# A change to a kernel

A Trainium2 kernel in raw Bass. Each change is traced through the code before it is run; then its result is given, and at the end why.

## The kernel

This version passes the check below. Parts that the changes do not touch are left out, as marked.

~~~python
from contextlib import ExitStack
import concourse.bass as bass
from concourse import mybir
ALU = mybir.AluOpType
ACT = mybir.ActivationFunctionType
AX_X = mybir.AxisListType.X
F32 = mybir.dt.float32
BF16 = mybir.dt.bfloat16
I32 = mybir.dt.int32
DVE_ENGINE = mybir.EngineType.DVE
PE_ENGINE = mybir.EngineType.PE
ACT_ENGINE = mybir.EngineType.Activation
P = 128
TILES = 4
GE = TILES * P
SG = 4
SE = SG * GE
W = 64
EPS = 1e-5
NEWTON = 3
NEWTON_START = 0x5f375a86
RSTD_STEPS = 3 + 3 * NEWTON
BT = 4
XCH = 2
RING = 4
PAIR = 2
PE2 = PAIR * GE
EF_LAG, MSG_LAG, H_LAG, SUM_LAG, ADD_LAG, SUPER_LAG = 1, 2, 3, 3, 4, 6
RAW, RAW_BEFORE = 8, 4
ORDER = [0, 2, 1, 3]
SRC_AT, DST_AT = 7, 15
def gnn_kernel(nc, x, src, dst, edge_attr, edge_weight, We1, be1, We2, be2, Wt, bt, Wn1, bn1, Wn2, bn2, out):
    N, C = x.shape
    E, F = edge_attr.shape
    SUPERS = 1 + E // SE
    G = SUPERS * SG
    SHARED = SUPERS * SE - E
    PAIRS = G // PAIR
    BODY = 4
    SLOTS = PAIR * BODY
    TURNS = SUPERS // 2
    SPAN_TABLES = 4
    SUFFIX_STEPS = next(n for n in range(16) if 1 << n >= SUPERS)
    STEPS = PAIRS + SUPER_LAG - 1
    ROWS = [P, G - P]
    BN = BT * P
    FULL = N // BN
    LAST = N - FULL * BN
    BLOCKS = [(P, BT)] * FULL + [(LAST, 1)]
    CHUNKS = FULL // XCH
    JOBS = BLOCKS + [(P, BT)] * RAW_BEFORE
    ZERO = -(-(N + W) // len(BLOCKS))
    assert C == P and F == 64 and E % SE and SUPERS % 2 == 0 and P < G <= 2 * P
    assert FULL % XCH == 0 and 0 < LAST <= P and 0 < SHARED <= GE
    assert TILES * C == BT * C and BT * C == BN and RAW == 2 * SG == SLOTS and RAW_BEFORE == SG
    table = nc.dram_tensor("node_table", (N, C), F32).ap()
    spans_dram = nc.dram_tensor("spans_dram", (G, 2), I32).ap()
    with ExitStack() as ctx:
        def sb(name, shape, dt=F32):
            return ctx.enter_context(nc.sbuf_tensor(name, shape, dt))
        def psum(name, shape):
            return ctx.enter_context(nc.psum_tensor(name, shape, F32))
        def sem(name):
            return ctx.enter_context(nc.semaphore(name))
# ... lines 65 to 72 left out
        bn2_all = sb("bn2_all", [P, C])
        x_sb = sb("x_sb", [P, len(BLOCKS), BT * C])
        staged_own = sb("staged_own", [P, 3, BT * C])
        raw_own = sb("raw_own", [P, RAW - RAW_BEFORE, GE])
        acc = sb("acc", [P, 2, N + W])
        sums, counts = acc[:, 0, :], acc[:, 1, :]
        zero_c = sb("zero_c", [P, 1])
        src_rows = sb("src_rows", [P, 2, GE], I32)
        dst_rows = sb("dst_rows", [P, 2, GE], I32)
        span_f = sb("span_f", [P, 2, 2])
        span_i = sb("span_i", [P, 2, 2], I32)
        src_e = sb("src_e", [P, G, TILES], I32)
        raw_e = sb("raw_e", [P, RAW, TILES], I32)
        dst_e = sb("dst_e", [P, G, TILES])
        dst_more = sb("dst_more", [P, TILES])
        spans = sb("spans", [1, G, 2], I32)
        widths = sb("widths", [1, G])
        widest = sb("widest", [1, SUPERS], I32)
        widest_all = sb("widest_all", [1, 1], I32)
        least_from = sb("least_from", [1, 2, 2 * SUPERS])
        lowest = sb("lowest", [1, SUPERS], I32)
        ea = [sb(f"ea{i}", [P, SG, TILES * F]) for i in range(2)]
        ew = [sb(f"ew{i}", [P, SG, GE]) for i in range(2)]
        eaT = sb("eaT", [P, 2, PAIR * 2 * P])
        h1 = sb("h1", [P, 2, PE2])
        tw = sb("tw", [P, 2, PE2])
        efw = sb("efw", [P, 2, PE2])
        gathered = sb("gathered", [P, SLOTS, GE])
        h = sb("h", [P, SLOTS, GE])
        onehot = sb("onehot", [P, 2, PAIR * TILES, W])
# ... lines 103 to 106 left out
        table_sb = ([h1[:, b // 2, b % 2 * GE:(b % 2 + 1) * GE] for b in range(RING)] + [tw[:, 0, 0:GE]]
                    + [gathered[:, b, :] for b in range(SLOTS)])
        raw_rows = ([h[:, SLOTS - RAW_BEFORE + g, :] for g in range(RAW_BEFORE)]
                    + [raw_own[:, g, :] for g in range(RAW - RAW_BEFORE)])
# ... lines 111 to 127 left out
        raw_xT = onehot[:, 1, :, :].rearrange("p t w -> p (t w)")
        wn1_in, weights_in, late_in, src_in, dst_in = (
            sem(n) for n in ("wn1_in", "weights_in", "late_in", "src_in", "dst_in"))
        x_in = [sem(f"x_in{i}") for i in range(CHUNKS + 1)]
        table_out = [sem(f"table_out{i}") for i in range(3)]
        span_out, spans_in = sem("span_out"), sem("spans_in")
        ea_in = [sem(f"ea_in{i}") for i in range(2)]
        ew_in = [sem(f"ew_in{i}") for i in range(2)]
        raw_e_in = [sem(f"raw_e_in{i}") for i in range(3)]
        raw_in = [sem(f"raw_in{i}") for i in range(RAW)]
        gather_in = [sem(f"gather_in{i}") for i in range(BODY)]
        last_gather_in = [sem(f"last_gather_in{i}") for i in range(1 + TILES)]
        y_out = sem("y_out")
        ident_ready, zero_ready, window_ids_ready, tables_zero = (
            sem(n) for n in ("ident_ready", "zero_ready", "window_ids_ready", "tables_zero"))
        xT_ps, xT_ready, table_ps, table_ready = (sem(n) for n in ("xT_ps", "xT_ready", "table_ps", "table_ready"))
        raw_xT_ps, raw_xT_ready, raw_ps, raw_ready = (
            sem(n) for n in ("raw_xT_ps", "raw_xT_ready", "raw_ps", "raw_ready"))
        src_cast, dst_cast, dst_moved = sem("src_cast"), sem("dst_cast"), sem("dst_moved")
        dst_shifted = sem("dst_shifted")
        src_ps, dst_ps, src_e_ready, dst_e_ready = (
            sem(n) for n in ("src_ps", "dst_ps", "src_e_ready", "dst_e_ready"))
        span_found, span_ready, spans_ready = (sem(n) for n in ("span_found", "span_ready", "spans_ready"))
        eaT_ps, eaT_ready, h1_ps, h1_ready, tw_ready = (
            sem(n) for n in ("eaT_ps", "eaT_ready", "h1_ps", "h1_ready", "tw_ready"))
        ef_ps, efw_ready, msg_ps, pre_ready, h_ready = (
            sem(n) for n in ("ef_ps", "efw_ready", "msg_ps", "pre_ready", "h_ready"))
        onehot_ready, hits_ready, last_counted = (sem(n) for n in ("onehot_ready", "hits_ready", "last_counted"))
        sum_ps, sums_ready, acc_added, y_copied = (
            sem(n) for n in ("sum_ps", "sums_ready", "acc_added", "y_copied"))
        last_pre, last_h = sem("last_pre"), sem("last_h")
        more_first, more_onehot, more_moved, more_hits, more_counted, more_sum, more_added = (
            sem(n) for n in ("more_first", "more_onehot", "more_moved", "more_hits", "more_counted", "more_sum",
                             "more_added"))
        staged, lowest_step, mean_var_ready = sem("staged"), sem("lowest_step"), sem("mean_var_ready")
# ... lines 163 to 167 left out
            def __init__(self, name, rows, n, at, free, bank, sums, counts, y, x_at):
                self.rows, self.bank, self.sums, self.counts, self.y, self.x_at = rows, bank, sums, counts, y, x_at
                self.at = at
                self.stats = sb(f"{name}_stats", [rows, n, 6])
                self.y_ps, self.y_ready, self.stats_ready, self.moments_ready = (
                    sem(f"{name}_{what}") for what in ("y_ps", "y_ready", "stats_ready", "moments_ready"))
                self.rstd_step, self.shift_ready, self.y_done = (
                    sem(f"{name}_{what}") for what in ("rstd_step", "shift_ready", "y_done"))
                self.free = free
        def tiled(a):
            return a.rearrange("p (t c) -> p t c", c=C)
# ... lines 179 to 184 left out
        def by_block(a):
            return a[0:FULL * BN].rearrange("(b p t) c -> p b (t c)", p=P, t=BT), a[FULL * BN:N]
        x_blocks, x_last = by_block(x)
        out_blocks, out_last = by_block(out)
        table_blocks, table_last = by_block(table)
        def wait(eng, semaphore, value):
            if not (isinstance(value, int) and value <= 0):
                eng.wait_ge(semaphore, value)
        def wait_table(eng):
            for r, n in enumerate((RING, RING, len(BLOCKS) - 2 * RING)):
                eng.wait_ge(table_out[r], 16 * n)
        def live(i, k, lag):
            return not isinstance(i, int) or 0 <= i * BODY + k - lag < PAIRS
        def upto(n):
            return min(n, PAIRS) if isinstance(n, int) else n
        def super_at(i, k):
            return i * 2 + (k - SUPER_LAG) // 2
        def super_live(i, k):
            return k % 2 == 0 and (not isinstance(i, int) or 0 <= super_at(i, k) < SUPERS)
        def super_place(k):
            return (k - SUPER_LAG) * PAIR % SLOTS
        checked = {}
        def straight_line(eng, step, finish):
            for s in range(STEPS):
                if s == BODY:
                    eng.wait_ge(spans_ready, SPAN_TABLES)
                    eng.nop(nofuse=True)
                step(s // BODY, s % BODY)
                finish(s // BODY, s % BODY)
        def main_loop(eng, engine, step, finish, end, held):
            checked[engine] = False
            for k in range(BODY):
                step(0, k)
            before = dict(held)
            eng.wait_ge(spans_ready, SPAN_TABLES)
            eng.nop(nofuse=True)
            most = nc.values_load(widest_all[0:1, 0:1], engines=(engine,), min_val=0, max_val=N - 1)
            with eng.If(most < W):
                for s in range(BODY, STEPS):
                    step(s // BODY, s % BODY)
                    finish(s // BODY, s % BODY)
                eng.nop(nofuse=True)
                end()
            with eng.Else():
                checked[engine] = True
                held.clear()
                held.update(before)
                for k in range(BODY):
                    step(1, k)
                    finish(1, k)
                held.clear()
                with eng.Fori(2, TURNS) as i:
                    for k in range(BODY):
                        step(i, k)
                        finish(i, k)
                held.clear()
                for s in range(PAIRS, STEPS):
                    step(s // BODY, s % BODY)
                    finish(s // BODY, s % BODY)
                eng.nop(nofuse=True)
                end()
        STAGE, TILE, Y, SCALE, ROWS_AT = 0, 1, 3, 0, 1
        def count_blocks(eng, name):
            blocks = eng.alloc_register(name)
            eng.reg_mov(blocks, 0)
            return blocks
        def lowest_of(engine, i):
            return nc.values_load(lowest[0:1, bass.ds(i * 2 - 2, 1)], engines=(engine,), min_val=0, max_val=N - 1)
        def finish_one(eng, blocks, low, work, last):
            b = eng.snap(blocks, min_val=0, max_val=FULL)
            with eng.If(low - b * BN >= BN):
                work(eng.snap(blocks, min_val=0, max_val=FULL - 1))
                if last:
                    eng.reg_add(blocks, blocks, 1)
        def widest_of(engine, m):
            return nc.values_load(widest[0:1, bass.ds(m, 1)], engines=(engine,), min_val=0, max_val=N - 1)
        def span_of(engine, g):
            return (nc.values_load(spans[0:1, bass.ds(g, 1), 0], engines=(engine,), min_val=0, max_val=N - 1),
                    nc.values_load(spans[0:1, bass.ds(g, 1), 1], engines=(engine,), min_val=0, max_val=N - 1))
        def least_of(engine, g):
            return nc.values_load_multi_w_load_instructions(
                spans[0:1, bass.ds(g, PAIR), 0], engines=(engine,), min_val=0, max_val=N - 1,
                skip_runtime_bounds_check_because="the least of the group's nodes, which the inputs bound")[1]
        def by_group(a):
            return [a[E - SE:E].rearrange("(g e) -> g e", e=GE),
                    a[0:(P - SG) * GE].rearrange("(g e) -> g e", e=GE),
                    a[(P - SG) * GE:(G - SG) * GE].rearrange("(g e) -> g e", e=GE)]
        col, row = "(c a) -> c a", "(a c) -> a c"
# ... lines 273 to 279 left out
        N_WEIGHTS = len(loads_act) + len(loads_sp)
        @block.sync
        def _(sp):
            def load_x(c):
                sp.dma_start(x_sb[:, c * XCH:(c + 1) * XCH, :],
                             x_blocks[:, c * XCH:(c + 1) * XCH, :]).then_inc(x_in[c], 16)
            def load_rows(tile, a, landed):
                last, first, second = by_group(a)
                for to, of in ((tile[0:SG, 0, :], last), (tile[SG:P, 0, :], first), (tile[0:ROWS[1], 1, :], second)):
                    sp.dma_start(to, of).then_inc(landed, 16)
            def load_edges(slot, start):
                sp.dma_start(ea[slot][:, :, :],
                             edge_attr[bass.ds(start, SE), :].rearrange("(g p j) f -> p g (j f)", p=P, j=TILES))\
                    .then_inc(ea_in[slot], 16)
            def load_weights_of(slot, start):
                sp.dma_start(ew[slot][:, :, :].rearrange("p g e -> p (g e)"),
                             edge_weight[bass.ds(start, SE)].rearrange("(a e) -> a e", a=1).to_broadcast([P, SE]))\
                    .then_inc(ew_in[slot], 16)
            def load_raw_e(n, a, b):
                part = src[E - SE:E] if a < SG else src[0:SE]
                sp.dma_start(raw_e[:, a:b, :], part.rearrange("(g p j) -> p g j", p=P, j=TILES)
                             [:, a % SG:(b - 1) % SG + 1, :]).then_inc(raw_e_in[n], 16)
            load_raw_e(0, 0, 2)
            for c in range(CHUNKS):
                load_x(c)
                if c == 1:
                    load_raw_e(1, 2, 4)
                if c == 3:
                    load_raw_e(2, 4, 8)
                    load_rows(src_rows, src, src_in)
            sp.dma_start(x_sb[0:LAST, FULL, 0:C], x_last).then_inc(x_in[CHUNKS], 16)
            load_rows(dst_rows, dst, dst_in)
            for to, of in loads_sp:
                sp.dma_start(to, of).then_inc(weights_in, 16)
            for b, (rows, n) in enumerate(BLOCKS):
                sp.wait_ge(table_ready, b + 1)
                sp.dma_start(table_blocks[:, b, :] if b < FULL else table_last,
                             table_sb[b][0:rows, 0:n * C]).then_inc(table_out[min(b // RING, 2)], 16)
                if b == RING:
                    load_edges(0, E - SE)
            load_weights_of(0, E - SE)
            sp.wait_ge(span_ready, 2)
            for r in range(2):
                sp.dma_start(spans_dram[r * P:r * P + ROWS[r], :], span_i[0:ROWS[r], r, :]).then_inc(span_out, 16)
            load_edges(1, 0)
            sp.wait_ge(span_out, 32)
            sp.dma_start(spans[:, :, :], spans_dram.rearrange("(a g) k -> a g k", a=1)).then_inc(spans_in, 16)
            for to, of in loads_late:
                sp.dma_start(to, of).then_inc(late_in, 16)
            load_weights_of(1, 0)
            for m in range(2, SUPERS):
                sp.wait_ge(eaT_ps, (m - 1) * 2)
                load_edges(m % 2, (m - 1) * SE)
                sp.wait_ge(tw_ready, (m - 1) * 2)
                load_weights_of(m % 2, (m - 1) * SE)
            sp.wait_ge(last.y_done, 1)
            sp.dma_start(out_last, x_sb[0:LAST, FULL, 0:C]).then_inc(y_out, 16)
        @block.gpsimd
        def _(pool):
            pool.memset(ident[:, :], 0.0).then_inc(ident_ready, 1)
            pool.wait_ge(ident_ready, 1)
            pool.affine_select(out=ident[:, :], in_=ident[:, :], compare_op=ALU.not_equal, fill=1.0,
                               base=0, pattern=[[-1, P]], channel_multiplier=1).then_inc(ident_ready, 1)
            pool.iota(window_ids[:, :], pattern=[[1, W]], base=0, channel_multiplier=0,
                      allow_small_or_imprecise_dtypes=True).then_inc(window_ids_ready, 1)
            pool.memset(zero_c[:, :], 0.0).then_inc(zero_ready, 1)
            def gather_rows(to, rows, index, landed):
                pool.indirect_dma_start(to, None, rows, bass.IndirectOffsetOnAxis(index, 0)).then_inc(landed, 16)
            for g in range(RAW):
                if g % 2 == 0 and g <= SG:
                    pool.wait_ge(raw_e_in[g // 2], 16)
                for t in range(TILES):
                    gather_rows(raw_rows[g][:, t * C:(t + 1) * C], x, raw_e[:, g, ORDER[t]:ORDER[t] + 1], raw_in[g])
            pool.wait_ge(src_e_ready, 2)
            wait_table(pool)
            for p in range(RAW // PAIR, PAIRS):
                if p >= RAW // PAIR + BODY:
                    pool.wait_ge(pre_ready, p - (BODY - 1))
                    pool.nop(nofuse=True)
                for q in range(PAIR):
                    for t in range(TILES):
                        if p < PAIRS - 1:
                            landed = gather_in[p % BODY]
                        else:
                            landed = last_gather_in[0 if q == 0 else 1 + t]
                        gather_rows(gathered[:, p % BODY * PAIR + q, t * C:(t + 1) * C], table,
                                    src_e[:, p * PAIR + q, t:t + 1], landed)
        @block.scalar
        def _(act):
            for to, of in loads_first:
                act.dma_start(to, of).then_inc(wn1_in, 16)
            for to, of in loads_act:
                act.dma_start(to, of).then_inc(weights_in, 16)
            act.wait_ge(zero_ready, 1)
            nc.scalar.activation(shift[:, 0:1], zero_c[:, :], ACT.Sigmoid).then_inc(full.y_done, 1)
            def zero_counts(b):
                at = slice(b * ZERO, min(N + W, (b + 1) * ZERO))
                nc.scalar.activation(counts[:, at], zero_c[:, :].to_broadcast([P, at.stop - at.start]), ACT.Copy)\
                    .then_inc(tables_zero, 1)
            for b, (rows, n) in enumerate(JOBS):
                act.wait_ge(xT_ps, b + 1)
                wait(act, table_ps, b - (RING - 1))
                nc.scalar.activation(xT[:, b % RING, 0:n, 0:rows],
                                     xT_banks[b % 2].rearrange("p (t n) -> p t n", t=BT)[:, 0:n, 0:rows],
                                     ACT.Copy).then_inc(xT_ready, 1)
                if b < len(BLOCKS):
                    zero_counts(b)
            for b in range(2):
# ... lines 388 to 393 left out
            def copy_sums(g, k):
                if g < PAIRS - 1:
                    act.wait_ge(sum_ps, g + 1)
                    nc.scalar.activation(found[:, k % BODY, :, 0, :], pair_sums, ACT.Copy).then_inc(sums_ready, 1)
                    return
                for q in range(PAIR):
                    act.wait_ge(sum_ps, g + 1 + q)
                    nc.scalar.activation(found[:, k % BODY, q, 0, :], last_sums[q], ACT.Copy).then_inc(sums_ready, 1)
            def relu(at):
                return nc.scalar.activation(at, at, ACT.Relu)
            def relu_last(at):
                act.wait_ge(last_pre, 1)
                relu(h[:, at, :]).then_inc(last_h, 1)
                for t in range(TILES):
                    act.wait_ge(last_pre, 2 + t)
                    relu(h[:, at + 1, t * C:(t + 1) * C]).then_inc(last_h, 1)
            def copy_raw(n):
                act.wait_ge(raw_xT_ps, n + 1)
                nc.scalar.activation(raw_xT, raw_bank, ACT.Copy).then_inc(raw_xT_ready, 1)
            def step(i, k):
                s = i * BODY + k
                if live(i, k, ADD_LAG):
                    copy_sums(s - ADD_LAG, k - ADD_LAG)
                if TILE < k <= TILE + BT // 2 and 1 <= i < TURNS:
                    if k == TILE + 1:
                        low["now"] = lowest_of(ACT_ENGINE, i)
                    finish_one(act, blocks, low["now"], lambda b: copy_tiles((k - TILE - 1) * 2), False)
                if live(i, k, H_LAG):
                    g = s - H_LAG
                    at = g % BODY * PAIR
                    if g < PAIRS - 1:
                        act.wait_ge(pre_ready, g + 1)
                        relu(h[:, at:at + PAIR, :].rearrange("p q e -> p (q e)")).then_inc(h_ready, 1)
                    else:
                        relu_last(at)
                if live(i, k, 0):
                    act.wait_ge(eaT_ps, s + 1)
                    nc.scalar.activation(eaT[:, k % 2, :], psT[:, :], ACT.Copy).then_inc(eaT_ready, 1)
                if s < RAW - RAW_BEFORE - 1:
                    copy_raw(s)
                if s == 0:
                    act.wait_ge(table_out[0], 16 * RING)
                    relu_h1(s)
                    act.wait_ge(table_out[1], 16 * RING)
                if live(i, k, 0):
                    if s % 2 == 0:
                        act.wait_ge(ew_in[s // 2 % 2], s // BODY * 16 + 16)
                    wait(act, efw_ready, s - 1)
                    nc.scalar.activation(
                        tw[:, s % 2, :].rearrange("c (o i m) -> c o i m", o=2, i=2),
                        ew[s // 2 % 2][:, s % 2 * PAIR:(s % 2 + 1) * PAIR, :]
                        .rearrange("c q (p i o) -> c o i (q p)", i=2, o=2),
                        ACT.Sigmoid, bias=bt_c[:, :], scale=wt_c[:, :]).then_inc(tw_ready, 1)
                    if s:
                        relu_h1(s)
                if s == RAW - RAW_BEFORE - 2:
                    copy_raw(s + 1)
            def relu_h1(s):
                act.wait_ge(h1_ps, s + 1)
                nc.scalar.activation(h1[:, s % 2, :], psH[:, :, :].rearrange("p r e -> p (r e)"), ACT.Relu,
                                     bias=be1_c[:, :]).then_inc(h1_ready, 1)
            def copy_tiles(t):
                nc.scalar.activation(y_rows[:, t:t + 2, :].rearrange("p t c -> p (t c)"), y_ps, ACT.Copy)\
                    .then_inc(y_copied, 1)
            def make_rows(room, b, tiles):
                act.wait_ge(room.shift_ready, b + 1)
                act.nop(nofuse=True)
                for t in tiles:
                    nc.scalar.activation(room.x_at(b, t, 1).rearrange("p a c -> p (a c)"), room.y[:, t, :],
                                         ACT.Identity, bias=shift[:, t:t + 1], scale=rstd[:, t:t + 1])\
                        .then_inc(room.y_done, 1)
            def make_block(b):
                make_rows(full, b, range(BT))
                store_block(b)
            def store_block(b):
                act.wait_ge(full.y_done, b * BT + (BT + full.free))
                act.dma_start(out_blocks[:, bass.ds(b, 1), :], x_sb[:, bass.ds(b, 1), :]).then_inc(y_out, 16)
            def finish(i, k):
                if k == ROWS_AT and 2 <= i <= TURNS:
                    finish_one(act, blocks, low["now"], make_block, True)
# ... lines 474 to 476 left out
            with act.If(b < FULL):
# ... lines 478 to 480 left out
                with act.If(b < FULL - 1):
                    with act.Fori(b + 1, FULL) as b:
                        make_block(b)
            act.wait_ge(y_out, 16 * (FULL + 1))
        @block.tensor
        def _(pe):
            def transpose_ids(a, b):
                rows = ids_f[0:ROWS[b], a, b, :].rearrange("g (p j) -> g j p", j=TILES)
                for q, j in enumerate(ORDER):
                    mm = nc.tensor.transpose(ids_banks[b][:, q * P:q * P + ROWS[b]], rows[:, j, :],
                                             ident[0:ROWS[b], 0:ROWS[b]])
                mm.then_inc((src_ps, dst_ps)[a], 1)
            def transpose_x(b):
                rows, n = JOBS[b]
                if b >= len(BLOCKS):
                    pe.wait_ge(raw_in[b - len(BLOCKS)], 16 * TILES)
                elif b % XCH == 0:
                    pe.wait_ge(x_in[b // XCH], 16)
# ... lines 499 to 504 left out
            def multiply_x(b):
                rows, n = JOBS[b]
                pe.wait_ge(xT_ready, b + 1)
                wait(pe, table_ready, b - 3)
                for q in range(n):
                    mm = nc.tensor.matmul(table_banks[b % 4][0:rows, q * P:(q + 1) * P], xT[:, b % RING, q, 0:rows],
                                          wn1[:, 0, :], start=True, stop=True)
                mm.then_inc(table_ps, 1)
# ... lines 513 to 557 left out
            def multiply_tile(rows, room, at, bank):
                nc.tensor.matmul(bank, room.sums[:, at], wn2[:, :], start=True, stop=False)
                return nc.tensor.matmul(bank, room.counts[:, at], bn2_all[:, :], start=False, stop=True)
            def node_tiles(b, t):
                if t == 0:
                    pe.wait_ge(staged, b * 2 + 2)
                    pe.nop(nofuse=True)
                for q in range(2):
                    mm = multiply_tile(P, full, slice((t + q) * P, (t + q + 1) * P), y_ps[:, q * C:(q + 1) * C])
                if t + 2 == BT:
                    mm.then_inc(full.y_ps, 1)
            def add_up(to, k, q, t):
                return nc.tensor.matmul(to, h[:, (k - SUM_LAG) % BODY * PAIR + q, t * C:(t + 1) * C],
                                        onehot[:, (k - SUM_LAG) % 2, q * TILES + t, :],
                                        start=(t == 0), stop=(t == TILES - 1))
            def step(i, k):
                s = i * BODY + k
                if checked[PE_ENGINE] and super_live(i, k):
                    more_windows(super_at(i, k), s, k, widest_of(PE_ENGINE, super_at(i, k)))
                raw = isinstance(i, int) and i == 0
                if k == TILE and not (isinstance(i, int) and not 1 <= i < TURNS):
                    low["now"] = lowest_of(PE_ENGINE, i)
                if raw and k == 3:
                    raw_product(3)
                    pe.wait_ge(late_in, 32)
                if live(i, k, 0):
                    wait(pe, eaT_ready, s)
                    if k % 2 == 0:
                        pe.wait_ge(ea_in[k // 2], i * 16 + 16)
                    for q in range(PAIR):
                        for a in range(2):
                            mm = nc.tensor.transpose(psT[:, (a * PAIR + q) * P:(a * PAIR + q + 1) * P],
                                                     ea[k // 2][:, k % 2 * PAIR + q, a * P:(a + 1) * P], ident[:, :])
                    mm.then_inc(eaT_ps, 1)
                if raw and k < 3:
                    raw_transposes(k)
                if not (raw and k == SUM_LAG):
                    sums_step(i, k, s)
                if live(i, k, MSG_LAG):
                    g = s - MSG_LAG
                    pe.wait_ge(efw_ready, g + 1)
                    for q in range(PAIR):
                        for t in range(TILES):
                            of = slice((t * PAIR + q) * P, (t * PAIR + q + 1) * P)
                            mm = nc.tensor.matmul(psM[:, q, t * P:(t + 1) * P], efw[:, (k - MSG_LAG) % 2, of],
                                                  wn1[:, 1, :], start=True, stop=True)
                    mm.then_inc(msg_ps, 1)
                if raw and k == SUM_LAG:
                    pe.wait_ge(raw_ready, RAW - RAW_BEFORE)
                    sums_step(i, k, s)
                if live(i, k, 0):
                    pe.wait_ge(eaT_ready, s + 1)
                    if raw and k == 0:
                        pe.wait_ge(dst_e_ready, 2)
                    for a in range(2):
                        mm = nc.tensor.matmul(psH[:, a, :], we1[a * F:(a + 1) * F, :],
                                              eaT[a * F:(a + 1) * F, k % 2, :], start=True, stop=True)
                    mm.then_inc(h1_ps, 1)
                if raw and k in (0, 2):
                    raw_product(k)
                if live(i, k, EF_LAG):
                    if raw and k == EF_LAG:
                        pe.wait_ge(table_ready, len(JOBS))
                        pe.wait_ge(h1_ready, 1)
                    if isinstance(i, int) and s - EF_LAG == PAIRS - 1:
                        pe.wait_ge(h1_ready, PAIRS)
                    for r in range(2):
                        mm = nc.tensor.matmul(psE[:, r, :], we2[:, :], h1[:, (k - EF_LAG) % 2, r * GE:(r + 1) * GE],
                                              start=True, stop=True)
                    mm.then_inc(ef_ps, 1)
                if raw and k == 1:
                    raw_product(1)
                if raw and k == 2:
                    raw_transposes(3)
# ... lines 632 to 645 left out
            def sum_last(k):
                pe.wait_ge(sums_ready, PAIRS - 1)
                for q in range(PAIR):
                    for t in range(TILES):
                        pe.wait_ge(last_h, 1 if q == 0 else 2 + t)
                        mm = add_up(last_sums[q], k, q, t)
                    mm.then_inc(sum_ps, 1)
            def raw_transposes(n):
                pe.wait_ge(raw_in[RAW_BEFORE + n], 16 * TILES)
                wait(pe, raw_ready, n)
                for q in range(TILES):
                    mm = nc.tensor.transpose(raw_bank[:, q * P:(q + 1) * P],
                                             raw_rows[RAW_BEFORE + n][:, q * C:(q + 1) * C], ident[:, :])
                mm.then_inc(raw_xT_ps, 1)
            def raw_product(n):
                pe.wait_ge(raw_xT_ready, n + 1)
                for q in range(TILES):
                    mm = nc.tensor.matmul(raw_bank[:, q * P:(q + 1) * P], raw_xT[:, q * P:(q + 1) * P],
                                          wn1[:, 0, :], start=True, stop=True)
                mm.then_inc(raw_ps, 1)
            def finish(i, k):
                pass
            def finish_all(b):
                pe.wait_ge(staged, b * 2 + 2)
                pe.nop(nofuse=True)
                for q in range(BT):
                    at = slice(q * P, (q + 1) * P)
                    mm = multiply_tile(P, full, at, full.bank[:, at])
                mm.then_inc(full.y_ps, 1)
            def finish_last():
                pe.wait_ge(acc_added, G)
                multiply_tile(LAST, last, slice(0, LAST), last.bank[0:LAST, 0:C]).then_inc(last.y_ps, 1)
            def end():
# ... lines 679 to 681 left out
                with pe.If(b < FULL):
# ... lines 683 to 691 left out
                    for q in range(BT):
                        nc.tensor.matmul(end_banks[q], full.sums[:, q * P:(q + 1) * P], wn2[:, :],
                                         start=False, stop=True).then_inc(end_ps if q < BT - 1 else full.y_ps, 1)
                    with pe.If(b < FULL - 1):
                        with pe.Fori(b + 1, FULL) as b:
# ... lines 697 to 702 left out
        def _(dve):
            def cast(a, rows, b, done):
                nc.vector.tensor_copy(ids_f[0:ROWS[b], a, b, :], rows[0:ROWS[b], b, :]).then_inc(done, 1)
            def spread(ids, b, ready):
                nc.vector.tensor_copy(ids[:, b * P:b * P + ROWS[b], :].rearrange("p g q -> p q g"),
                                      ids_banks[b].rearrange("p (q g) -> p q g", q=TILES)[:, :, 0:ROWS[b]])\
                    .then_inc(ready, 1)
            def find_spans(b):
                for n, op in enumerate((ALU.min, ALU.max)):
                    nc.vector.tensor_reduce(span_f[0:ROWS[b], b, n:n + 1], ids_f[0:ROWS[b], 1, b, :], AX_X, op)\
                        .then_inc(span_found, 1)
            def move_ids(b):
                nc.vector.tensor_scalar(ids_f[0:ROWS[b], 1, b, :], ids_f[0:ROWS[b], 1, b, :],
                                        span_f[0:ROWS[b], b, 0:1], None, ALU.subtract).then_inc(dst_shifted, 1)
            def add_bias(to, bank):
                rows, n = to.shape[0], to.shape[1] // C
                return nc.vector.tensor_tensor(
                    tiled(to), tiled(bank[0:rows, 0:n * C]),
                    bn1_all[0:rows, :].rearrange("p (a c) -> p a c", a=1).to_broadcast([rows, n, C]), ALU.add)
            def add_bias_of(b):
                rows, n = JOBS[b]
                dve.wait_ge(table_ps, b + 1)
                add_bias(table_sb[b][0:rows, 0:n * C] if b < len(BLOCKS) else raw_rows[b - len(BLOCKS)],
                         table_banks[b % 4]).then_inc(table_ready, 1)
            def find_lowest():
                dve.wait_ge(spans_in, 16)
                nc.vector.tensor_tensor(widths[:, :], spans[:, :, 1], spans[:, :, 0], ALU.subtract)\
                    .then_inc(spans_ready, 1)
                nc.vector.memset(least_from[:, :, :], float(N)).then_inc(lowest_step, 1)
                dve.wait_ge(spans_ready, 1)
                nc.vector.tensor_reduce(widest[:, :], widths[:, :].rearrange("a (m g) -> a m g", g=SG), AX_X, ALU.max)\
                    .then_inc(spans_ready, 1)
                dve.wait_ge(lowest_step, 1)
                nc.vector.tensor_reduce(least_from[:, 0, 0:SUPERS], spans[:, :, 0].rearrange("a (m g) -> a m g", g=SG),
                                        AX_X, ALU.min).then_inc(lowest_step, 1)
                dve.wait_ge(spans_ready, 2)
                nc.vector.tensor_reduce(widest_all[:, :], widest[:, :], AX_X, ALU.max).then_inc(spans_ready, 1)
                for n in range(SUFFIX_STEPS):
                    dve.wait_ge(lowest_step, n + 2)
                    nc.vector.tensor_tensor(least_from[:, (n + 1) % 2, 0:SUPERS], least_from[:, n % 2, 0:SUPERS],
                                            least_from[:, n % 2, 1 << n:(1 << n) + SUPERS], ALU.min)\
                        .then_inc(lowest_step, 1)
                dve.wait_ge(lowest_step, SUFFIX_STEPS + 2)
                nc.vector.tensor_copy(lowest[:, :], least_from[:, SUFFIX_STEPS % 2, 0:SUPERS]).then_inc(spans_ready, 1)
            def ids_part(b):
                if b == 5:
# ... lines 749 to 776 left out
            dve.wait_ge(weights_in, 16 * N_WEIGHTS)
            dve.wait_ge(tables_zero, 1 + len(BLOCKS))
            windows = dve.alloc_register("dve_windows")
            dve.reg_mov(windows, 0)
            wide_groups = dve.alloc_register("dve_wide_groups")
            dve.reg_mov(wide_groups, 0)
            def dst_of(g):
                return dst_e[:, bass.ds(g, 1), :].rearrange("p a t -> p (a t)")
            def find_hits(to, dst_at):
                tiles = to.shape[1]
                return nc.vector.tensor_tensor(
                    to, window_ids[:, :].rearrange("p (a w) -> p a w", a=1).to_broadcast([P, tiles, W]),
                    dst_at.rearrange("p (t a) -> p t a", a=1).to_broadcast([P, tiles, W]), ALU.is_equal)
            def add_tiles(to, hot):
                return nc.vector.tensor_reduce(to, hot.rearrange("p t w -> p w t"), AX_X, ALU.add)
            def add_at(to, lo, what):
                at = to[:, bass.ds(lo, W)]
                return nc.vector.tensor_tensor(at, at, what, ALU.add)
            def add_found(lo, place, q):
                at = acc[:, :, bass.ds(lo, W)]
                return nc.vector.tensor_tensor(at, at, found[:, place, q, :, :], ALU.add)
            def more_windows(m, s, wide):
                with dve.If(wide >= W):
                    dve.wait_ge(acc_added, upto(s - ADD_LAG) * PAIR)
                    for q in range(SG):
                        lo, hi = span_of(DVE_ENGINE, m * SG + q)
                        with dve.If(hi - lo >= W):
                            dve.reg_add(wide_groups, wide_groups, 1)
                            nc.vector.tensor_scalar(dst_more[:, :], dst_of(m * SG + q), -float(W), None, ALU.add)\
                                .then_inc(more_first, 1)
                            dve.wait_ge(more_first, dve.snap(wide_groups, min_val=1))
                            dve.nop(nofuse=True)
                            with dve.Fori(lo + W, hi + 1, W) as at:
# ... lines 810 to 823 left out
            ahead = {}
            def add_last(lo, place):
                g = G - 1
                dve.wait_ge(acc_added, g)
                add_at(counts, lo, found[:, place, 1, 1, :]).then_inc(last_counted, 1)
                if not checked[DVE_ENGINE]:
                    stage_first_counts()
                dve.wait_ge(sums_ready, PAIRS + 1)
                add_at(sums, lo, found[:, place, 1, 0, :]).then_inc(acc_added, 1)
            def make_pre(to, of, rows):
                return nc.vector.tensor_tensor(to, of, rows, ALU.add)
            def hot(g, k, q):
                find_hits(onehot[:, (k - MSG_LAG) % 2, q * TILES:(q + 1) * TILES, :],
                          dst_e[:, bass.ds(g * PAIR + q, 1), :].rearrange("p a t -> p (a t)")).then_inc(onehot_ready, 1)
            def step(i, k):
                s = i * BODY + k
# ... lines 840 to 863 left out
                if live(i, k, MSG_LAG):
# ... lines 865 to 867 left out
                    nc.vector.tensor_reduce(
                        found[:, (k - MSG_LAG) % BODY, :, 1, :],
                        onehot[:, (k - MSG_LAG) % 2, :, :].rearrange("p (q t) w -> p q w t", q=PAIR), AX_X, ALU.add)\
                        .then_inc(hits_ready, 1)
                if isinstance(i, int) and s == 0:
                    add_raw_bias(0)
                if live(i, k, MSG_LAG):
                    g = s - MSG_LAG
                    place = (k - MSG_LAG) % BODY
                    at = slice(place * PAIR, (place + 1) * PAIR)
                    dve.wait_ge(msg_ps, g + 1)
                    if isinstance(g, int) and g == PAIRS - 1:
                        pre_last(place * PAIR)
                    else:
                        if isinstance(g, int) and g < RAW // PAIR:
                            rows = raw_pairs[g]
                            if g < RAW_BEFORE // PAIR:
                                dve.wait_ge(table_ready, len(BLOCKS) + (g + 1) * PAIR)
                            else:
                                dve.wait_ge(raw_ready, (g + 1) * PAIR - RAW_BEFORE)
                        else:
                            rows = gathered[:, at, :]
                            dve.wait_ge(gather_in[place], (i - 1 if k < MSG_LAG else i) * (16 * TILES * PAIR))
                        make_pre(h[:, at, :], psM[:, :, :], rows).then_inc(pre_ready, 1)
                if isinstance(i, int) and s == 2:
                    add_raw_bias(2)
                if live(i, k, EF_LAG):
                    g = s - EF_LAG
                    dve.wait_ge(ef_ps, g + 1)
                    if isinstance(i, int) and s < ADD_LAG:
                        dve.wait_ge(tw_ready, g + 1)
                    nc.vector.scalar_tensor_tensor(efw[:, (k - EF_LAG) % 2, :],
                                                   psE[:, :, :].rearrange("p r e -> p (r e)"), be2_c[:, :],
                                                   tw[:, (k - EF_LAG) % 2, :], ALU.add, ALU.mult)\
                        .then_inc(efw_ready, 1)
                if isinstance(i, int) and s == 1:
                    add_raw_bias(1)
                    find_lowest()
                if k < BODY - 1 and live(i, k + 1, ADD_LAG):
                    ahead[k + 1] = least_of(DVE_ENGINE, (s + 1 - ADD_LAG) * PAIR)
            def add_raw_bias(n):
                dve.wait_ge(raw_ps, n + 1)
                add_bias(raw_rows[RAW_BEFORE + n], raw_bank).then_inc(raw_ready, 1)
            def pre_last(at):
                dve.wait_ge(last_gather_in[0], 16 * TILES)
                make_pre(h[:, at, :], psM[:, 0, :], gathered[:, at, :]).then_inc(last_pre, 1)
                for t in range(TILES):
                    of = slice(t * C, (t + 1) * C)
                    dve.wait_ge(last_gather_in[1 + t], 16)
                    make_pre(h[:, at + 1, of], psM[:, 1, of], gathered[:, at + 1, of]).then_inc(last_pre, 1)
            blocks = count_blocks(dve, "dve_blocks")
            def stage_one(b, to, of):
                nc.vector.tensor_copy(to.rearrange("c (t p) -> c t p", t=BT),
                                      of[:, bass.ds(b * BN, BN)].rearrange("c (p t) -> c t p", t=BT))\
                    .then_inc(staged, 1)
            def stage(b):
                stage_one(b, staged_counts, counts)
                stage_one(b, staged_sums, sums)
            def stage_first_counts():
                b = dve.snap(blocks, min_val=0, max_val=FULL)
                with dve.If(b < FULL):
                    dve.wait_ge(last_counted, 1)
                    dve.nop(nofuse=True)
                    stage_one(dve.snap(blocks, min_val=0, max_val=FULL - 1), staged_counts, counts)
            def make_y(room, b, n, product):
                nc.vector.scalar_tensor_tensor(room.y, room.x_at(b, 0, n), 2.0, product,
                                               ALU.mult, ALU.add).then_inc(room.y_ready, 1)
                dve.wait_ge(room.y_ready, b + 1)
                dve.nop(nofuse=True)
                for t in range(n):
                    nc.vector.bn_stats(room.stats[:, t, :], room.y[:, t, :]).then_inc(room.stats_ready, 1)
            def moments(room, b, n):
                dve.wait_ge(room.stats_ready, b * n + n)
                dve.nop(nofuse=True)
                for t in range(n):
                    nc.vector.bn_aggr(mean_var[0:room.rows, room.at, :][:, t, :], room.stats[:, t, :])\
                        .then_inc(room.moments_ready, 1)
                dve.wait_ge(room.moments_ready, b * n + n)
# ... lines 946 to 963 left out
            def find_shift(room, b, at):
                dve.wait_ge(room.rstd_step, b * RSTD_STEPS + RSTD_STEPS)
                nc.vector.scalar_tensor_tensor(shift[0:room.rows, at], mean_var[0:room.rows, at, 0], -1.0,
                                               rstd[0:room.rows, at], ALU.mult, ALU.mult).then_inc(room.shift_ready, 1)
            def scale(room, b, at):
                start_scale(room, b, at)
                for m in range(NEWTON):
                    newton(room, b, at, m)
                find_shift(room, b, at)
            def make_row(room, b, t):
                nc.vector.tensor_scalar(room.x_at(b, t, 1), room.y[:, t:t + 1, :],
                                        rstd[0:room.rows, room.at][:, t:t + 1], shift[0:room.rows, room.at][:, t:t + 1],
                                        ALU.mult, ALU.add).then_inc(room.y_done, 1)
            def block_y(b):
                dve.wait_ge(y_copied, b * 2 + 2)
                dve.nop(nofuse=True)
                make_y(full, b, BT, y_rows)
            def block_scale(b):
                moments(full, b, BT)
                scale(full, b, full.at)
            low = {}
            def finish(i, k):
                if k == SCALE and not (isinstance(i, int) and not 2 <= i <= TURNS):
                    finish_one(dve, blocks, lowest_of(DVE_ENGINE, i - 1), block_scale, True)
                if k == STAGE and not (isinstance(i, int) and not 1 <= i < TURNS):
                    wait(dve, acc_added, i * SLOTS - SLOTS)
                    low["now"] = lowest_of(DVE_ENGINE, i)
                    finish_one(dve, blocks, low["now"], stage, False)
                if k == Y and not (isinstance(i, int) and not 1 <= i < TURNS):
                    finish_one(dve, blocks, low["now"], block_y, False)
            def y_of(b):
                dve.wait_ge(full.y_ps, b + 1)
                dve.nop(nofuse=True)
                make_y(full, b, BT, tiled(full.bank[:, :]))
            def end_tile(b, t):
                return nc.vector.scalar_tensor_tensor(full.y[:, t:t + 1, :], full.x_at(b, t, 1), 2.0,
                                                      tiled(end_banks[t]), ALU.mult, ALU.add)
            def last_y():
                dve.wait_ge(last.y_ps, 1)
                make_y(last, 0, 1, tiled(last.bank[0:LAST, 0:C]))
                moments(last, 0, 1)
            def finish_all(b):
                stage(b)
                y_of(b)
                moments(full, b, BT)
                scale(full, b, full.at)
# ... lines 1010 to 1049 left out
_INS = ['x', 'src', 'dst', 'edge_attr_64', 'edge_weight', 'L0_gnn_We1', 'L0_gnn_be1', 'L0_gnn_We2', 'L0_gnn_be2',
        'L0_gnn_Wt', 'L0_gnn_bt', 'L0_gnn_Wn1', 'L0_gnn_bn1', 'L0_gnn_Wn2', 'L0_gnn_bn2']
_OUT = ((6250, 128), 'float32')
def kernel(**inputs):
# ... lines 1054 to 1059 left out
    for name in _INS:
        a = _np.ascontiguousarray(inputs[name])
        arrays[f"in_{name}"] = a
        args.append(nc.dram_tensor(f"in_{name}", a.shape, _mybir.dt.from_np(a.dtype), kind="ExternalInput").ap())
    shape, dtype = _OUT
    args.append(nc.dram_tensor("out_y", shape, _mybir.dt.from_np(_np.dtype(dtype)), kind="ExternalOutput").ap())
# ... lines 1066 to 1069 left out
~~~

## The check

Each version is built for the chip and then run in the instruction-level simulator with its race detector on. The run must end, and the outputs must be finite and agree with the reference within bounds. A version can fail by a data race, a semaphore race, a deadlock, NaN or inf, wrong values, a read of memory that it has not written, or a refusal by the build. The simulator fills memory that was never written with NaN and refuses most reads of bytes that still belong to an earlier tile.

## Change 1, to the kernel above

~~~diff
--- before.py
+++ after.py
@@ -9,6 +9,7 @@
 I32 = mybir.dt.int32
 DVE_ENGINE = mybir.EngineType.DVE
 PE_ENGINE = mybir.EngineType.PE
+SP_ENGINE = mybir.EngineType.SP
 ACT_ENGINE = mybir.EngineType.Activation
 P = 128
 TILES = 4
@@ -27,6 +28,7 @@
 PE2 = PAIR * GE
 EF_LAG, MSG_LAG, H_LAG, SUM_LAG, ADD_LAG, SUPER_LAG = 1, 2, 3, 3, 4, 6
 RAW, RAW_BEFORE = 8, 4
+FETCH_SUPERS = 6
 ORDER = [0, 2, 1, 3]
 SRC_AT, DST_AT = 7, 15
 def gnn_kernel(nc, x, src, dst, edge_attr, edge_weight, We1, be1, We2, be2, Wt, bt, Wn1, bn1, Wn2, bn2, out):
@@ -42,6 +44,7 @@
     SPAN_TABLES = 4
     SUFFIX_STEPS = next(n for n in range(16) if 1 << n >= SUPERS)
     STEPS = PAIRS + SUPER_LAG - 1
+    FETCHED = [2 * (m + FETCH_SUPERS) for m in range(2, SUPERS - FETCH_SUPERS + 1, FETCH_SUPERS)]
     ROWS = [P, G - P]
     BN = BT * P
     FULL = N // BN
@@ -85,6 +88,7 @@
         raw_e = sb("raw_e", [P, RAW, TILES], I32)
         dst_e = sb("dst_e", [P, G, TILES])
         dst_more = sb("dst_more", [P, TILES])
+        fetched = sb("fetched", [P, 2, C])
         spans = sb("spans", [1, G, 2], I32)
         widths = sb("widths", [1, G])
         widest = sb("widest", [1, SUPERS], I32)
@@ -137,7 +141,7 @@
         raw_in = [sem(f"raw_in{i}") for i in range(RAW)]
         gather_in = [sem(f"gather_in{i}") for i in range(BODY)]
         last_gather_in = [sem(f"last_gather_in{i}") for i in range(1 + TILES)]
-        y_out = sem("y_out")
+        y_out, fetched_in = sem("y_out"), sem("fetched_in")
         ident_ready, zero_ready, window_ids_ready, tables_zero = (
             sem(n) for n in ("ident_ready", "zero_ready", "window_ids_ready", "tables_zero"))
         xT_ps, xT_ready, table_ps, table_ready = (sem(n) for n in ("xT_ps", "xT_ready", "table_ps", "table_ready"))
@@ -327,11 +331,38 @@
             for to, of in loads_late:
                 sp.dma_start(to, of).then_inc(late_in, 16)
             load_weights_of(1, 0)
+            def fetch_rows(n, part, parts):
+                g = FETCHED[n] * PAIR + PAIR - 1
+                rows = src_rows[g % P:g % P + 1, g // P, :].rearrange("a (p j) -> a p j", j=TILES)
+                at = [q * P // parts for q in (part, part + 1)]
+                if part == 0 and n > 1:
+                    sp.wait_ge(pre_ready, FETCHED[n - 2] + 1)
+                _, picked = nc.values_load_multi_w_load_instructions(
+                    rows[:, at[0]:at[1], ORDER[TILES - 1]], engines=(SP_ENGINE,), min_val=0, max_val=N - 1,
+                    skip_runtime_bounds_check_because="the sources of the group's edges, which the inputs bound")
+                for p, row in enumerate(picked, at[0]):
+                    sp.dma_start(fetched[p:p + 1, n % 2, :], table[bass.ds(row, 1), :]).then_inc(fetched_in, 16)
+            def hand_over(n):
+                p = FETCHED[n]
+                sp.wait_ge(fetched_in, 16 * P * (n + 1))
+                sp.wait_ge(pre_ready, p - (BODY - 1))
+                sp.dma_start(gathered[:, p % BODY * PAIR + PAIR - 1, (TILES - 1) * C:TILES * C], fetched[:, n % 2, :])\
+                    .then_inc(gather_in[p % BODY], 16)
+            wait_table(sp)
             for m in range(2, SUPERS):
+                n, part = (m - 2) // FETCH_SUPERS, (m - 2) % FETCH_SUPERS
                 sp.wait_ge(eaT_ps, (m - 1) * 2)
                 load_edges(m % 2, (m - 1) * SE)
+                if part == 1 and n > 0:
+                    hand_over(n - 1)
+                if n < len(FETCHED):
+                    fetch_rows(n, 2 * part, 2 * FETCH_SUPERS)
                 sp.wait_ge(tw_ready, (m - 1) * 2)
                 load_weights_of(m % 2, (m - 1) * SE)
+                if n < len(FETCHED):
+                    fetch_rows(n, 2 * part + 1, 2 * FETCH_SUPERS)
+            if (SUPERS - 2) // FETCH_SUPERS * FETCH_SUPERS == SUPERS - 2:
+                hand_over(len(FETCHED) - 1)
             sp.wait_ge(last.y_done, 1)
             sp.dma_start(out_last, x_sb[0:LAST, FULL, 0:C]).then_inc(y_out, 16)
         @block.gpsimd
@@ -362,8 +393,9 @@
                             landed = gather_in[p % BODY]
                         else:
                             landed = last_gather_in[0 if q == 0 else 1 + t]
-                        gather_rows(gathered[:, p % BODY * PAIR + q, t * C:(t + 1) * C], table,
-                                    src_e[:, p * PAIR + q, t:t + 1], landed)
+                        if not (p in FETCHED and (q, t) == (PAIR - 1, TILES - 1)):
+                            gather_rows(gathered[:, p % BODY * PAIR + q, t * C:(t + 1) * C], table,
+                                        src_e[:, p * PAIR + q, t:t + 1], landed)
         @block.scalar
         def _(act):
             for to, of in loads_first:
~~~

### Trace

1. The diff, in order.
- Constants: adds `SP_ENGINE`, `FETCH_SUPERS = 6` and the list `FETCHED`.
- Buffers: adds `fetched` [P, 2, C] F32, 1 KiB per partition, in two halves.
- Semaphores: adds `fetched_in`.
- SP: adds `fetch_rows` (register loads from `src_rows`, one-row DMAs from `table` to `fetched`), `hand_over` (a DMA from `fetched` to a quarter of `gathered`, incrementing `gather_in`), `wait_table(sp)` before the m loop, and calls to `fetch_rows` in the m loop and to `hand_over` in and after it.
- Pool: skips one of the eight gathers for each pair in `FETCHED`.

2. Sizes. N = 6250 gives FULL = 12 and LAST = 106. E is not printed. The asserts need SUPERS even, G above 128 and at most 256, so SUPERS is an even number from 34 to 64. SUPERS = 52 serves as the trial value: G = 208, PAIRS = 104. The range gives m = 2, 8, ..., 44, so `FETCHED` = 16, 28, 40, 52, 64, 76, 88, 100. All are divisible by 4, so all use `gather_in[0]` and place 0.

3. Is every fetched block handed over? `hand_over(n - 1)` runs at part 1 of block n, at m = 9, 15, ..., 51 for 52 supers. At m = 51, n = 8, so `hand_over(7)` runs. With SUPERS - 2 a multiple of 6 the line after the loop does the last one. A remainder of 1 would lose one, but SUPERS is even, so remainders are 0, 2 or 4. Closed.

4. Does `gather_in[0]` still reach DVE's counts? DVE waits on multiples of 16 * TILES * PAIR = 128. Pair 16 gets 7 * 16 from Pool and 16 from SP, which is 128. Could increments of pair 20 fill in for pair 16? Pool issues pair 20 after `pre_ready` 17, which pair 16's add raises, and that add follows the full count. SP's increment for pair 16 follows `pre_ready` 13, so pair 12 is consumed. Closed as far as the counts go.

5. Destination of the hand-over: `gathered[:, 1, 3C:4C]` for p = 16. Its previous reader is the add of pair 12, and `sp.wait_ge(pre_ready, p - (BODY - 1))` = 13 covers it. Pool no longer writes that quarter for p = 16. Pool's next write there, for pair 20, waits for 17. Closed.

6. Right rows? Pair 16 with q = 1 is group 33. `src_rows[33, 0, :]` viewed as p, j at j = ORDER[3] = 3 matches `transpose_ids`, which puts j = ORDER[t] in column t. For p = 100, g = 201: row 73 of plane 1, below ROWS[1] = 80. Boundaries q * 128 // 12 run 0, 10, 21, 32, ..., 128 and meet without a gap. Values agree.

7. Who orders SP's register reads of `src_rows` after its loads? SP has no `src_in` wait in the printed lines. At m = 2 it waits `eaT_ps` 2, and PE passes `dst_e_ready` 2 within step 0, before step 1's transposes. The DVE id work that leads there is in `ids_part`, partly left out, so the exact chain for the `src` half is not visible. The passing Pool code depends on `src_e_ready` from the same stage. No fault is shown here.

8. `table` reads: `wait_table(sp)` requires 16 times the stores on each of the three semaphores before the first row DMA. This closes the DRAM read-after-write.

9. Deadlock? For block n, hand-over of p = 4 + 12n happens at m = 3 + 6n, after `load_edges` of that m. DVE needs the data at step p + 2. PE's step p + 2 needs the edges of super (p + 2) / 2 = m, already issued. SP waits `pre_ready` p - 3, raised at step p - 2. For n = 1: p = 16, m = 9, `eaT_ps` 16, `pre_ready` 13. No cycle. `load_weights_of(9)` then waits `tw_ready` 16, which is pair 15 and independent of pair 16's add. Closed.

10. Reuse of a half of `fetched`: block 2 writes half 0 after `pre_ready` 17. Pair 16's add waited for the hand-over DMA through the full count of `gather_in[0]`, so that DMA had finished reading. Closed.

11. Does `fetched_in` identify the block that landed? Order of SP issue around the first hand-over:
- m = 2 to 7: all 128 row DMAs of block 0, total 2048 when all land.
- m = 8, n = 1, part 0: `fetch_rows(1, 0, 12)` issues 10 DMAs and `fetch_rows(1, 1, 12)` issues 11, each incrementing the same `fetched_in`.
- m = 9, part 1: `hand_over(0)` waits `fetched_in` >= 16 * 128 * 1 = 2048.
By then up to 149 DMAs, worth 2384, may be counted. Block 1's 21 can supply 336 of the 2048 while some of block 0's are outstanding.

12. Does anything close step 11? For n = 1, part 0 has no `pre_ready` wait (`n > 1`), and no `fetched_in` wait stands between the last DMA of block 0 and the first of block 1. The waits on `eaT_ps` 14, `tw_ready` 14 and `eaT_ps` 16 come from PE and ACT work on edges, which never reads `fetched`. For n = 2 the wait `pre_ready` >= 17 concerns block 0, not block 1. All DMAs come from SP, but the Trainium skill's DMA page says completion is not FIFO per issuing engine, and that two DMAs in flight on one semaphore can let a wait pass before the earlier one has landed. So the wait for 2048 can be met by different sets of increments.

13. Middle trip: `hand_over(3)` at m = 27 waits 8192, after block 4's first 21 DMAs at m = 26. Last: `hand_over(7)` at m = 51 waits 16384 with n = 8, for which no fetches exist, so that one is exact. All earlier ones share the flaw. Other even SUPERS in the range also have at least two blocks, so `hand_over(0)` has it whatever E is.

14. Consequence: the hand-over DMA could read a row of `fetched` half 0 that has not landed. This data race follows from the same wait. Its root is the ambiguous count.

15. Legality and space. SP issues plain DMAs with the same dtype, and a register-offset DRAM row is an ordinary source. Row writes to `fetched` partitions are disjoint. The new 1 KiB cannot be totalled against the limit, since allocation lines are left out. Visible buffers come near 200 KiB, so a small build risk remains.

16. Weighing: the counts on `gather_in` add up, and slot reuse, rows and progress hold. The fault met first is `sp.wait_ge(fetched_in, 16 * P * (n + 1))` at `hand_over(0)`, with 21 later DMAs already incrementing the same semaphore and nothing ordering the two blocks. The program structure gives this on every schedule, even where the data happen to land in order. The forecast is a semaphore race, with the data race on `fetched` as its second face.

Verdict before the run: it fails with a semaphore race (chance of passing: 10 in 100).

### Result

The version failed with a semaphore race.

~~~text
SemaphoreRace: SP (I-1199) waits for semaphore $142 fetched_in >= 2048, which can be met by SP (I-138) (incremented it to 16), SP (I-143) (incremented it to 32), SP (I-148) (incremented it to 48), SP (I-153) (incremented it to 64), SP (I-158) (incremented it to 80), SP (I-163) (incremented it to 96), SP (I-168) (incremented it to 112), SP (I-173) (incremented it to 128), SP (I-178) (incremented it to 144), SP (I-183) (incremented it to 160), SP (I-213) (incremented it to 176), SP (I-218) (incremented it to 192), SP (I-223) (incremented it to 208), SP (I-228) (incremented it to 224), SP (I-233) (incremented it to 240), SP (I-238) (incremented it to 256), SP (I-243) (incremented it to 272), SP (I-248) (incremented it to 288), SP (I-253) (incremented it to 304), SP (I-258) (incremented it to 320), SP (I-263) (incremented it to 336), SP (I-293) (incremented it to 352), SP (I-298) (incremente
~~~

## Why change 1 failed

Another version passed the same check. Against the failing version (the hunks that bear on the fault; 6 others are left out):

~~~diff
--- before.py
+++ after.py
@@ -141,7 +143,8 @@
         raw_in = [sem(f"raw_in{i}") for i in range(RAW)]
         gather_in = [sem(f"gather_in{i}") for i in range(BODY)]
         last_gather_in = [sem(f"last_gather_in{i}") for i in range(1 + TILES)]
-        y_out, fetched_in = sem("y_out"), sem("fetched_in")
+        y_out, rows_in, gather_few = (sem(n) for n in ("y_out", "rows_in", "gather_few"))
+        fetched_in = [sem(f"fetched_in{i}") for i in range(2)]
         ident_ready, zero_ready, window_ids_ready, tables_zero = (
             sem(n) for n in ("ident_ready", "zero_ready", "window_ids_ready", "tables_zero"))
         xT_ps, xT_ready, table_ps, table_ready = (sem(n) for n in ("xT_ps", "xT_ready", "table_ps", "table_ready"))
@@ -341,13 +346,13 @@
                     rows[:, at[0]:at[1], ORDER[TILES - 1]], engines=(SP_ENGINE,), min_val=0, max_val=N - 1,
                     skip_runtime_bounds_check_because="the sources of the group's edges, which the inputs bound")
                 for p, row in enumerate(picked, at[0]):
-                    sp.dma_start(fetched[p:p + 1, n % 2, :], table[bass.ds(row, 1), :]).then_inc(fetched_in, 16)
+                    sp.dma_start(fetched[p:p + 1, n % 2, :], table[bass.ds(row, 1), :]).then_inc(fetched_in[n % 2], 16)
             def hand_over(n):
                 p = FETCHED[n]
-                sp.wait_ge(fetched_in, 16 * P * (n + 1))
+                sp.wait_ge(fetched_in[n % 2], 16 * P * (n // 2 + 1))
                 sp.wait_ge(pre_ready, p - (BODY - 1))
                 sp.dma_start(gathered[:, p % BODY * PAIR + PAIR - 1, (TILES - 1) * C:TILES * C], fetched[:, n % 2, :])\
-                    .then_inc(gather_in[p % BODY], 16)
+                    .then_inc(rows_in, 16)
             wait_table(sp)
             for m in range(2, SUPERS):
                 n, part = (m - 2) // FETCH_SUPERS, (m - 2) % FETCH_SUPERS
~~~

`hand_over(0)` waits `sp.wait_ge(fetched_in, 16 * P * (n + 1))`, that is 2048, the value in the message. SP issues block 0's 128 one-row DMAs at m = 2 to 7. At m = 8 it issues block 1's first 10 + 11 = 21 on the same `fetched_in`, and at m = 9 it reaches the wait. By then 149 DMAs can supply 2384, so different sets of increments meet 2048. The printed list is cut off after block 0 increments. That block 1's 21 are the others is likely.

The waits between the two blocks (`eaT_ps`, `tw_ready`) concern edge work and do not order row DMAs. The deciding rule is the Trainium skill's DMA page: completion is not FIFO per issuing engine, and in-flight DMAs sharing one semaphore can satisfy a wait early. The message applies the same rule.

The repair makes `fetched_in` two semaphores, increments `fetched_in[n % 2]`, and waits `16 * P * (n // 2 + 1)`. Block 2, the next user of semaphore 0, is issued at m = 14, after SP passed `hand_over(0)` at m = 9. That cures the fault. A chip could be harmed too: by that page the full count would not prove the rows landed, so stale rows could enter `gathered`. How often is not run.

The trace in hindsight. The forecast was right. Steps 11 and 12 decided it: 128 DMAs of block 0, then 10 + 11 of block 1, with no wait separating them before 2048. The message's value 2048 confirms step 11, and its I-number jump after ten increments fits the 10-row first part. The result also settles step 15's build doubt, since the simulator was reached. Step 14's data race is a consequence; the passing version lacks it. Step 4's sharing of `gather_in[0]` by Pool and SP is not settled, because the run stopped at `fetched_in`; the passing version increments `rows_in` in `hand_over` instead. Step 7 rested on the left-out `ids_part`, and step 2 on a trial SUPERS of 52.

To carry over. When DMAs are prefetched in blocks on one cumulative semaphore, check whether any DMA of the next block is issued before the wait for the previous block's total without being ordered after the increments which that wait counts; if so, give the blocks that overlap separate semaphores.
